# Reordering the start-up work of the first attention body: query-weight product, modulation products, gate products and first normalisation

A Trainium2 kernel in raw Bass, reviewed for correctness before it was run.

## The reference

~~~python
import numpy as np
import jax
import jax.numpy as jnp
def _softmax(x, axis=-1):
    return jax.nn.softmax(x, axis=axis)
def _gelu(x):
    return jax.nn.gelu(x, approximate=True)
def _silu(x):
    return jax.nn.silu(x)
def _sigmoid(x):
    return jax.nn.sigmoid(x)
def _layernorm(x, axis=-1, eps=1e-05):
    m = jnp.mean(x, axis=axis, keepdims=True)
    v = jnp.var(x, axis=axis, keepdims=True)
    return (x - m) / jnp.sqrt(v + eps)
def _scatter_add(tgt, idx, src, axis=0):
    return tgt.at[idx].add(src)
def _segment_sum(src, seg, n):
    return jax.ops.segment_sum(src, seg, n)
kernel_name = 'mk_adaln_d1_jaxref_r8_e26deb'
def setup_inputs(seed: int=0):
    np.random.seed(seed)
    _w = jnp.asarray
    def _L0_attn_setup():
        import jax, jax.numpy as jnp
        import numpy as np
        DIM = 256
        HEADS = 16
        HEAD_DIM = DIM // HEADS
        KVC = 64
        QC = 128
        B, S = (2, 256)
        ROPE_BASE = 10000.0
        def apply_rope(x):
            b, s, h, d = x.shape
            half = d // 2
            inv_freq = 1.0 / ROPE_BASE ** (jnp.arange(0, d, 2, dtype=jnp.float32) / d)
            ang = jnp.arange(s, dtype=jnp.float32)[:, None] * inv_freq[None, :]
            cos = jnp.cos(ang)[None, :, None, :].astype(x.dtype)
            sin = jnp.sin(ang)[None, :, None, :].astype(x.dtype)
            xs = x.reshape(b, s, h, half, 2)
            x0, x1 = (xs[..., 0], xs[..., 1])
            r0 = x0 * cos - x1 * sin
            r1 = x1 * cos + x0 * sin
            return jnp.stack([r0, r1], axis=-1).reshape(b, s, h, d)
        key = jax.random.key(seed)
        ks = jax.random.split(key, 9)
        def w(k, shape):
            fan_in = shape[0]
            return jax.random.normal(k, shape, dtype=jnp.float32) / np.sqrt(fan_in)
        return {'x': jax.random.normal(ks[0], (B, S, DIM), dtype=jnp.float32), 'w_kv_down': w(ks[1], (DIM, KVC)), 'w_kv_up_k': w(ks[2], (KVC, HEADS * HEAD_DIM)), 'w_kv_up_v': w(ks[3], (KVC, HEADS * HEAD_DIM)), 'w_q_down': w(ks[4], (DIM, QC)), 'w_q_up': w(ks[5], (QC, HEADS * HEAD_DIM)), 'w_k_rope': w(ks[6], (DIM, HEAD_DIM)), 'w_q_rope': w(ks[7], (DIM, HEAD_DIM)), 'w_out': w(ks[8], (HEADS * HEAD_DIM, DIM))}
    _L0_attn_in = _L0_attn_setup()
    def _L0_ffn_setup():
        import jax, jax.numpy as jnp
        import numpy as np
        B, S, D, H = (4, 256, 256, 1024)
        def fwht(x):
            orig_shape = x.shape
            n = orig_shape[-1]
            x = x.reshape(-1, n)
            h = 1
            while h < n:
                xb = x.reshape(-1, n // (2 * h), 2, h)
                a = xb[:, :, 0, :]
                b = xb[:, :, 1, :]
                x = jnp.stack([a + b, a - b], axis=2).reshape(-1, n)
                h *= 2
            scale = jnp.asarray(1.0 / np.sqrt(n), dtype=x.dtype)
            return (x * scale).reshape(orig_shape)
        key = jax.random.key(seed)
        kx, k1, k2, k3 = jax.random.split(key, 4)
        x = jax.random.normal(kx, (B, S, D), dtype=jnp.float32)
        W1 = jax.random.normal(k1, (H, D), dtype=jnp.float32) * (1.0 / np.sqrt(D))
        W2 = jax.random.normal(k2, (D, H), dtype=jnp.float32) * (1.0 / np.sqrt(H))
        W3 = jax.random.normal(k3, (H, D), dtype=jnp.float32) * (1.0 / np.sqrt(D))
        return {'x': x, 'W1': W1, 'W2': W2, 'W3': W3}
    _L0_ffn_in = _L0_ffn_setup()
    _L0_c = _w((lambda *s: np.random.randn(*s).astype(np.float32) * 0.05)(8, 256))
    _L0_wmod = _w((lambda *s: np.random.randn(*s).astype(np.float32) * 0.05)(256, 6 * 256) * 256 ** (-0.5))
    _d = {'L0_attn_x': _L0_attn_in['x'], 'L0_attn_w_kv_down': _L0_attn_in['w_kv_down'], 'L0_attn_w_kv_up_k': _L0_attn_in['w_kv_up_k'], 'L0_attn_w_kv_up_v': _L0_attn_in['w_kv_up_v'], 'L0_attn_w_q_down': _L0_attn_in['w_q_down'], 'L0_attn_w_q_up': _L0_attn_in['w_q_up'], 'L0_attn_w_k_rope': _L0_attn_in['w_k_rope'], 'L0_attn_w_q_rope': _L0_attn_in['w_q_rope'], 'L0_attn_w_out': _L0_attn_in['w_out'], 'L0_ffn_W1': _L0_ffn_in['W1'], 'L0_ffn_W2': _L0_ffn_in['W2'], 'L0_ffn_W3': _L0_ffn_in['W3'], 'L0_c': _L0_c, 'L0_wmod': _L0_wmod}
    _x0 = _d['L0_attn_x']
    _d['L0_attn_x'] = jax.random.normal(jax.random.fold_in(jax.random.key(seed), 1), (8, 512, 256), dtype=_x0.dtype)
    del _x0
    return _d
def reference(L0_attn_x, L0_attn_w_kv_down, L0_attn_w_kv_up_k, L0_attn_w_kv_up_v, L0_attn_w_q_down, L0_attn_w_q_up, L0_attn_w_k_rope, L0_attn_w_q_rope, L0_attn_w_out, L0_ffn_W1, L0_ffn_W2, L0_ffn_W3, L0_c, L0_wmod):
    def _L0_attn_ref(x, w_kv_down, w_kv_up_k, w_kv_up_v, w_q_down, w_q_up, w_k_rope, w_q_rope, w_out):
        import jax, jax.numpy as jnp
        import numpy as np
        DIM = 256
        HEADS = 16
        HEAD_DIM = DIM // HEADS
        KVC = 64
        QC = 128
        B, S = (2, 256)
        ROPE_BASE = 10000.0
        def apply_rope(x):
            b, s, h, d = x.shape
            half = d // 2
            inv_freq = 1.0 / ROPE_BASE ** (jnp.arange(0, d, 2, dtype=jnp.float32) / d)
            ang = jnp.arange(s, dtype=jnp.float32)[:, None] * inv_freq[None, :]
            cos = jnp.cos(ang)[None, :, None, :].astype(x.dtype)
            sin = jnp.sin(ang)[None, :, None, :].astype(x.dtype)
            xs = x.reshape(b, s, h, half, 2)
            x0, x1 = (xs[..., 0], xs[..., 1])
            r0 = x0 * cos - x1 * sin
            r1 = x1 * cos + x0 * sin
            return jnp.stack([r0, r1], axis=-1).reshape(b, s, h, d)
        b, s, _ = x.shape
        kv_latent = x @ w_kv_down
        k_c = (kv_latent @ w_kv_up_k).reshape(b, s, HEADS, HEAD_DIM)
        v_c = (kv_latent @ w_kv_up_v).reshape(b, s, HEADS, HEAD_DIM)
        k_r = jnp.broadcast_to((x @ w_k_rope)[:, :, None, :], (b, s, HEADS, HEAD_DIM))
        k_r = apply_rope(k_r)
        k = jnp.concatenate([k_c, k_r], axis=-1)
        q_c = (x @ w_q_down @ w_q_up).reshape(b, s, HEADS, HEAD_DIM)
        q_r = jnp.broadcast_to((x @ w_q_rope)[:, :, None, :], (b, s, HEADS, HEAD_DIM))
        q_r = apply_rope(q_r)
        q = jnp.concatenate([q_c, q_r], axis=-1)
        scale = 1.0 / np.sqrt(2 * HEAD_DIM)
        scores = jnp.einsum('bqhd,bkhd->bhqk', q, k) * scale
        attn = jax.nn.softmax(scores, axis=-1)
        out = jnp.einsum('bhqk,bkhd->bqhd', attn, v_c).reshape(b, s, HEADS * HEAD_DIM)
        return out @ w_out
    def _L0_ffn_ref(x, W1, W2, W3):
        import jax, jax.numpy as jnp
        import numpy as np
        B, S, D, H = (4, 256, 256, 1024)
        def fwht(x):
            orig_shape = x.shape
            n = orig_shape[-1]
            x = x.reshape(-1, n)
            h = 1
            while h < n:
                xb = x.reshape(-1, n // (2 * h), 2, h)
                a = xb[:, :, 0, :]
                b = xb[:, :, 1, :]
                x = jnp.stack([a + b, a - b], axis=2).reshape(-1, n)
                h *= 2
            scale = jnp.asarray(1.0 / np.sqrt(n), dtype=x.dtype)
            return (x * scale).reshape(orig_shape)
        up_gate = jnp.einsum('bsd,hd->bsh', x, W1)
        up_lin = jnp.einsum('bsd,hd->bsh', x, W3)
        hidden = jax.nn.silu(up_gate) * up_lin
        hidden = fwht(hidden)
        out = jnp.einsum('bsh,dh->bsd', hidden, W2)
        return out
    x = L0_attn_x
    mod = (_silu(L0_c) @ L0_wmod).reshape(L0_c.shape[0], 6, 1, -1)
    sa, ca, ga, sb, cb, gb = (mod[:, 0], mod[:, 1], mod[:, 2], mod[:, 3], mod[:, 4], mod[:, 5])
    ga = (2 * (ga >= 0) - 1) * jnp.maximum(jnp.abs(ga), 0.25)
    gb = (2 * (gb >= 0) - 1) * jnp.maximum(jnp.abs(gb), 0.25)
    h = _layernorm(x, axis=-1) * (1 + ca) + sa
    x = x + ga * _L0_attn_ref(h, L0_attn_w_kv_down, L0_attn_w_kv_up_k, L0_attn_w_kv_up_v, L0_attn_w_q_down, L0_attn_w_q_up, L0_attn_w_k_rope, L0_attn_w_q_rope, L0_attn_w_out)
    h = _layernorm(x, axis=-1) * (1 + cb) + sb
    x = x + gb * _L0_ffn_ref(h, L0_ffn_W1, L0_ffn_W2, L0_ffn_W3)
    return x
_drawn_inputs = setup_inputs
def setup_inputs(seed=0):
    import zlib
    import numpy as np
    out = dict(_drawn_inputs(seed))
    spreads = {}
    factors = {'L0_attn_w_k_rope': 4.194, 'L0_attn_w_q_rope': 4.242}
    for name, (base, spread) in spreads.items():
        noise = np.random.default_rng([zlib.crc32(name.encode()), seed]).standard_normal(out[name].shape)
        drawn = base * np.exp(spread * noise) if base else spread * noise
        out[name] = jnp.asarray(drawn.astype(out[name].dtype))
    for name, factor in factors.items():
        out[name] = (out[name] * factor).astype(out[name].dtype)
    return out
~~~

## The kernel before

This version passed the check below.

Parts that the change does not touch are left out, as marked.

~~~python
import concourse.bass as bass
from concourse import mybir
from contextlib import ExitStack
def adaln_block(nc, x_in, first_in, wmod, wq_in, wb_in, w1t, w3t, w2t, trig_in, hada_in, out):
    f32 = mybir.dt.float32
    f32r = mybir.dt.float32r
    ALU = mybir.AluOpType
    ACT = mybir.ActivationFunctionType
    AX = mybir.AxisListType
    P = 128
    B, S, D = x_in.shape
    TT = S // P
    DT = D // P
    HD = trig_in.shape[0] // 4
    HEADS = D // HD
    LAT = P - trig_in.shape[0]
    HID = w1t.shape[1]
    HT = HID // P
    J = 4
    NG = HEADS // J
    STEPS = NG * TT
    LEAD = 6
    PART = 2 * HD
    MROW = 3 * PART
    SCALE = float(1.0 / (2 * HD) ** 0.5)
    EPS = 1e-5
    TILES = J * STEPS
    STACK_DMAS = 3 + 6
    LOADED = 16 * STACK_DMAS
    FW = HT * D // S
    MAXB, SCB, PVB, MISC = 0, 3, 6, 7
    GB, UB, OB = 0, 2, 4
    ctx = ExitStack()
    sem = lambda name: ctx.enter_context(nc.semaphore(name))
    sb = lambda name, shape, dt=f32: ctx.enter_context(nc.sbuf_tensor(name, shape, dt))
    flat = lambda t: t.rearrange("p a s -> p (a s)")
    with ctx:
        ps = ctx.enter_context(nc.psum_tensor("ps", [P, 8, 512], f32))
        inv_dram = nc.dram_tensor("inv_dram", (2 * J, S), f32, kind="Internal").ap()
        gates_dram = nc.dram_tensor("gates_dram", (B, 2 * D), f32, kind="Internal").ap()
# ... lines 41 to 51 left out
        Q_LO, Q_HI, K_HI, K_LO = range(4)
# ... lines 53 to 61 left out
        QS = J * S // P
# ... lines 63 to 73 left out
        def layer(*tensors):
            with ExitStack() as region:
                return [region.enter_context(nc.sbuf_tensor(*tensor)) for tensor in tensors]
# ... lines 77 to 86 left out
        _, wmod_sb, wq_raw, wb_raw, _, hid_lo = layer(
            ("places_0_to_2", [P, (NG - 1) * J * 2 * S], f32), ("wmod_sb", [P, DT, 6 * D + 2 * D], f32),
            ("wq_raw", [P, 2 * D], f32), ("wb_raw", [P, 4 * D], f32), ("rest_of_probs", [P, 2 * J * S - 6 * D], f32),
            ("hid_lo", [P, HT, S], f32r))
        first_in_sb, wmod_a, wmod_b, w_in, trig_in_sb = (sem(n) for n in ("first_in_sb", "wmod_a", "wmod_b", "w_in", "trig_in_sb"))
        x_first, x_second, x_rest = sem("x_first"), sem("x_second"), sem("x_rest")
        silu_c = sem("silu_c")
        mod_psum, mod_sb = sem("mod_psum"), sem("mod_sb")
        wq_psum, w_hi_done, w_lo_done, wq_lo_done = (sem(n) for n in ("wq_psum", "w_hi_done", "w_lo_done", "wq_lo_done"))
        gate_psum, gate_step, gate_sb, gates_sent = (sem(n) for n in ("gate_psum", "gate_step", "gate_sb", "gates_sent"))
        consts, ones_set = sem("consts"), sem("ones_set")
        stats_done, aggr_done, eps_added, rstd_done = (sem(n) for n in ("stats_done", "aggr_done", "eps_added", "rstd_done"))
        centred, xn_done, mod_copied = sem("centred"), sem("xn_done"), sem("mod_copied")
        h_ready, h_hi_done, h_lo_done = sem("h_ready"), sem("h_hi_done"), sem("h_lo_done")
        max_full, max_free = sem("max_full"), sem("max_free")
# ... lines 102 to 123 left out
        TASKS = [
# ... lines 125 to 130 left out
        FIRST, SECOND = ("ln", "nxt"), ("cur", "ln", "nxt")
        MIDDLE, LAST = ("prev", "cur", "ln", "nxt"), ("prev", "cur", "ln", "ffn")
        class Body:
            def __init__(self, b, kinds, normalised=None):
                self.b, self.kinds = b, kinds
                self.prev, self.cur, self.nxt, self.ffn = (k in kinds for k in ("prev", "cur", "nxt", "ffn"))
                self.normalised = normalised or (b + 2, 0)
                self.tasks = [t for t in TASKS if t[2] in kinds]
            def at(self, step):
                return [t[1] for t in self.tasks if t[0] == step]
            def used(self, name):
                uses = lambda kinds: sum(t[2] in kinds for t in TASKS)
                here = [t[1] for t in self.tasks].index(name)
                if self.kinds == FIRST:
                    return here
                if self.kinds == SECOND:
                    return uses(FIRST) + here
                return self.b * uses(MIDDLE) + (uses(FIRST) + uses(SECOND) - uses(MIDDLE) + here)
        def bank_read(name, n):
            if name == "kvrope":
# ... lines 151 to 158 left out
        def task_before(k, name):
# ... lines 160 to 162 left out
            if at:
                return here[at - 1]
            if k.kinds == FIRST:
                return None
            kinds = {SECOND: FIRST, MIDDLE: SECOND, LAST: MIDDLE}[k.kinds]
            before = [t for t in TASKS if t[2] in kinds][-1]
            return before[1], sequence[before[2]] - 1
        def on(engine, body):
            body(Body(-1, FIRST))
            body(Body(0, SECOND))
            with engine.Fori(1, B - 2) as b:
# ... lines 174 to 186 left out
        def on2(engine, body):
            body(0, True)
            with engine.Fori(1, B - 1) as b:
                body(b, True)
            body(B - 1, False)
        def wait(engine, semaphore, value):
# ... lines 193 to 202 left out
        TAIL_OUT_AT = HT - 2
        NORMALISE_AT = [(7, 0), (7, 2), (8, 0), (8, 2), (11, 0)]
        block = ctx.enter_context(nc.Block())
        @block.sync
        def _(sp):
# ... lines 208 to 210 left out
            sp.dma_start(wmod_sb[:, :, 0:2 * D], wmod_rows[:, :, 0:2 * D]).then_inc(wmod_a, 16)
            sp.dma_start(wq_raw[:, :], wq_in).then_inc(w_in, 16)
            sp.dma_start(wb_raw[:, :], wb_in).then_inc(w_in, 16)
            sp.dma_start(trig[LAT:P, :], trig_in).then_inc(trig_in_sb, 16)
            sp.dma_start(wmod_sb[:, :, 2 * D:6 * D], wmod_rows[:, :, 2 * D:6 * D]).then_inc(wmod_b, 16)
# ... lines 216 to 307 left out
                load_gate(b, 1)
                pieces = 1 if b < B - 1 else 2
                for i in range(pieces):
                    tiles = slice(i * TT // pieces, (i + 1) * TT // pieces)
                    sp.wait_ge(res_done, TT * b + tiles.stop)
                    sp.dma_start(out[b].rearrange("(t p) d -> p t d", p=P)[:, tiles, :], x[:, b, tiles, :]).then_inc(stored, 16)
            sp.wait_ge(stored, 16 * (B + 1))
        @block.tensor
        def _(pe):
            def modulation(bank, chunks):
                for i, chunk in enumerate(chunks):
                    for t in range(DT):
                        col = chunk * D + t * P
                        for kt in range(DT):
                            last = nc.tensor.matmul(ps[:, bank, (i * DT + t) * B:(i * DT + t + 1) * B],
                                                    wmod_sb[:, kt, col:col + P], silu_ct[:, kt, :],
                                                    start=kt == 0, stop=kt == DT - 1)
                last.then_inc(mod_psum, 1)
            pe.wait_ge(silu_c, 1)
            pe.wait_ge(wmod_a, 16)
            modulation(MISC, (0, 1))
            pe.wait_ge(w_in, 32)
            for t in range(DT):
                last = nc.tensor.matmul(ps[:, PVB, t * D:(t + 1) * D], wq_raw[:, t * P:(t + 1) * P],
                                        wq_raw[:, D:2 * D], start=True, stop=True)
            last.then_inc(wq_psum, 1)
            def later_modulation():
                pe.wait_ge(wmod_b, 16)
                modulation(SCB, (3, 4))
            def raw_gates():
                for i, chunk in enumerate((2, 5)):
                    for kt in range(DT):
                        last = nc.tensor.matmul(ps[0:B, SCB + 1, i * D:(i + 1) * D], silu_ct[:, kt, :],
                                                wmod_sb[:, kt, chunk * D:(chunk + 1) * D],
                                                start=kt == 0, stop=kt == DT - 1)
                last.then_inc(gate_psum, 1)
            def product(dst, pairs, n_terms, start=True):
                for i, (a, b) in enumerate(pairs):
                    last = nc.tensor.matmul(dst, a, b, start=start and i == 0, stop=i == n_terms - 1)
                return last
            def transposed(bank, n):
                for t in range(TT):
                    last = nc.tensor.transpose(ps[:, bank, t * P:(t + 1) * P], xn[:, t, n * P:(n + 1) * P], ident)
                return last
            def project_out(bank, n):
                for i in range(2):
                    tokens = slice((2 * n + i) * P, (2 * n + i + 1) * P)
                    pairs = [(a[:, kt, tokens], w[:, 2 + kt, :])
                             for a, w in terms_of((attn_hi, attn_lo), (wb_hi, wb_lo)) for kt in range(DT)]
                    last = product(ps[:, bank, i * D:(i + 1) * D], pairs, len(pairs))
                return last
            def prob_v(b, s):
                pg, pt = divmod(s, TT)
# ... lines 361 to 364 left out
                for j in range(J):
                    last = nc.tensor.matmul(ps[2 * HD * j:2 * HD * (j + 1), PVB, :],
                                            v_ones[:, pt, J * pg + j, :, :].rearrange("p d o -> p (d o)"),
                                            probs[:, s % 2, j, :], start=pt == 0, stop=pt == TT - 1)
                last.then_inc(pv_done, 1)
            def task(k, name):
                bank = MISC
                before = task_before(k, name)
                if before:
# ... lines 374 to 376 left out
                if name[:2] == "hT":
                    wait(pe, xn_done, 2 * (k.b + 2))
                    last = transposed(bank, n)
                elif name == "kvrope":
                    wait(pe, h_hi_done, DT * (k.b + 2))
                    wait(pe, h_lo_done, DT * (k.b + 2))
                    pairs = [(w[:, t, :], h[:, t, :]) for w, h in terms_of((wkr_hi, wkr_lo), (h_hi, h_lo)) for t in range(DT)]
                    last = product(ps[:, bank, :], pairs, len(pairs))
                elif name[0] == "q":
                    pairs = [(w[:, t, n * P:(n + 1) * P], h[:, t, :])
                             for w, h in terms_of((wq_hi, wq_lo), (h_hi, h_lo)) for t in range(DT)]
                    last = product(ps[:, bank, :], pairs, len(pairs))
                elif name[0] == "k":
                    wait(pe, kv_lo_done, k.b + 2)
                    cols = slice(n * P, (n + 1) * P)
                    last = product(ps[:, bank, :], [(wb_hi[:, 0, cols], kv[:, :]), (wb_lo[0:LAT, 0, cols], kv[0:LAT, :])], 2)
                elif name[0] == "v":
                    for i in range(2):
                        tokens = slice((2 * n + i) * P, (2 * n + i + 1) * P)
                        last = product(ps[:, bank, i * D:(i + 1) * D],
                                       [(kv[:, tokens], wb_hi[:, 1, :]), (kv[0:LAT, tokens], wb_lo[0:LAT, 1, :])], 2)
                elif name[:4] == "maxT":
                    nb = k.b + 1 if n == 0 else k.b
                    wait(pe, max_free, TILES * nb + J * TT * (n + 1))
                    for t in range(TT):
                        last = nc.tensor.transpose(ps[0:J, bank, t * P:(t + 1) * P], maxima[n % 2][:, t, :], ident)
                elif name[:2] == "fw":
                    pe.wait_ge(w_loaded[2], 16)
                    last = nc.tensor.matmul(ps[:, bank, :], hada[:, :], w2_raw[:, :, :].rearrange("p t d -> p (t d)")[:, n * S:(n + 1) * S],
                                            start=True, stop=True)
                else:
                    wait(pe, attn_lo_done, DT * k.b)
                    last = project_out(bank, n)
                last.then_inc(misc_full, 1)
            def body(k):
                if k.kinds == SECOND:
                    pe.wait_ge(ones_set, NG)
                    pe.wait_ge(consts, 2)
                    pe.wait_ge(mod_sb, 4)
                    pe.wait_ge(gate_sb, 1)
                for s in range(STEPS):
                    g, kt = divmod(s, TT)
                    ahead = max_at(k, s)
                    if k.kinds == FIRST and s == 0:
                        pe.wait_ge(mod_sb, 2)
                    if k.kinds == FIRST and s == 3:
                        pe.wait_ge(w_hi_done, 3)
                        pe.wait_ge(w_lo_done, 2)
                        pe.wait_ge(wq_lo_done, 1)
                    if k.kinds == FIRST and s == 2:
                        later_modulation()
                    if k.kinds == FIRST and s == 5:
                        raw_gates()
                    def max_tile(j):
                        n, mg, qt = ahead
                        if qt == 0 and j == 0:
                            wait(pe, stack_loaded[mg], LOADED * (n + 1))
                        at = J * (TT * mg + qt) + j
                        tile = TILES * n + at
                        wait(pe, max_free, tile + (1 - max_ago[at]))
                        nc.tensor.matmul(ps[:, MAXB + max_turn[at], :], stack[mg][0:MROW, j, 0, qt * P:(qt + 1) * P],
                                         stack[mg][0:MROW, j, 1, :], start=True, stop=True).then_inc(max_full, 1)
                    def score_tile(j):
                        if kt == 0 and j == 0:
                            wait(pe, max_loaded, 16 * (NG * k.b + g + 1))
                        at = J * s + j
                        wait(pe, exp_done, TILES * k.b + (at + 1 - sc_ago[at]))
                        nc.tensor.matmul(ps[:, SCB + sc_turn[at], :], stack[g][0:MROW + 1, j, 1, kt * P:(kt + 1) * P],
                                         stack[g][0:MROW + 1, j, 0, :], start=True, stop=True).then_inc(sc_full, 1)
                    for j, tile in ((0, max_tile), (0, score_tile), (1, max_tile), (1, score_tile), (2, max_tile),
                                    (2, score_tile), (3, max_tile), (3, score_tile)):
# ... lines 448 to 457 left out
            def body2(b, nxt):
# ... lines 459 to 462 left out
                for m in range(HT):
# ... lines 464 to 475 left out
                    if first_body and m == TAIL_OUT_AT:
# ... lines 477 to 479 left out
                        pe.wait_ge(pv_copied, NG * B)
                        for i, bank in enumerate((MISC, PVB)):
                            project_out(bank, i).then_inc(tail_full, 1)
                    if m == transpose_at(first_body) and nxt:
# ... lines 484 to 489 left out
                    pe.wait_ge(w2_split, DT)
                wait(pe, h_ready, DT * (n + 2) if nxt else DT * (n + 1))
                wait(pe, out_free, TT * b)
                for m in range(HT):
                    wait(pe, hid_hi_done, HT * b + m + 1)
                    wait(pe, hid_lo_done, HT * b + m + 1)
                    for t in range(TT):
                        rows = slice(t * P, (t + 1) * P)
                        for i, (h, w) in enumerate(terms_of((hid_hi, hid_lo), (w2_hi, w2_lo))):
                            last = nc.tensor.matmul(ps[:, OB + t, 0:D], h[:, m, rows], w[:, m, :],
                                                    start=m == 0 and i == 0, stop=m == HT - 1 and i == 2)
                        if m == HT - 1:
                            last.then_inc(out_full, 1)
            on2(pe, body2)
        @block.scalar
        def _(act):
            act.wait_ge(first_in_sb, 16)
            nc.scalar.activation(silu_ct[:, :, :].rearrange("p t b -> p (t b)"), ct, ACT.Silu).then_inc(silu_c, 1)
            nc.scalar.copy(flat(wkr_hi[:, :, :]), wkr_raw).then_inc(w_hi_done, 1)
            act.wait_ge(w_in, 32)
            nc.scalar.copy(flat(wb_hi[:, :, :]), wb_raw[:, :]).then_inc(w_hi_done, 1)
            act.wait_ge(wq_psum, 1)
            nc.scalar.copy(flat(wq_hi[:, :, :]), ps[:, PVB, :]).then_inc(w_hi_done, 1)
            def modulate(n, i, bank):
                if i == 0:
                    wait(act, mod_copied, n + 1)
                nc.scalar.activation(h_raw[:, i, :], ps[:, bank, :], ACT.Identity,
                                     scale=mod_now[:, 2 + i:3 + i], bias=mod_now[:, i:i + 1]).then_inc(h_ready, 1)
            def h_hi_part(n, i):
                wait(act, h_ready, DT * n + i + 1)
                nc.scalar.copy(h_hi[:, i, :], h_raw[:, i, :]).then_inc(h_hi_done, 1)
            def copy_pv(n, g):
                wait(act, pv_done, STEPS * n + TT * (g + 1))
                wait(act, pv_parted, 32 * (NG * n + g))
                nc.scalar.copy(pv_sb[:, :], ps[:, PVB, :]).then_inc(pv_copied, 1)
            def attn_hi_part(n, i):
                wait(act, norm_done, DT * n + i + 1)
                wait(act, y_gated_done, 2 * n)
                nc.scalar.copy(attn_hi[:, i, :], attn[:, i, :]).then_inc(attn_hi_done, 1)
            def body(k):
                for s in range(STEPS):
                    for j in range(J):
                        if s % TT == 0 and j == J - 1:
                            if s == 0 and k.prev:
                                copy_pv(k.b - 1, NG - 1)
                            elif s and k.cur:
                                copy_pv(k.b, s // TT - 1)
                        if (s, j) == (7, 0) and k.prev:
                            attn_hi_part(k.b - 1, 1)
                        if (s, j) == (15, 2) and k.cur:
                            attn_hi_part(k.b, 0)
                        if j == J // 2:
                            for name in k.at(s):
                                read_task(k, name)
                        if s in (1, 2) and j == 0:
                            h_hi_part(k.b + 1, s - 1)
                        if k.cur:
                            exponentials(k, s, j)
            def exponentials(k, s, j):
                wait(act, sc_full, TILES * k.b + J * s + j + 1)
                if j == 0:
                    wait(act, pv_done, STEPS * k.b + s - 1)
                nc.scalar.activation(probs[:, s % 2, j, :], ps[:, SCB + sc_turn[J * s + j], :], ACT.Exp, scale=SCALE).then_inc(exp_done, 1)
            def read_task(k, name):
                bank = MISC
                n = int(name[-1]) if name[-1].isdigit() else 0
                if name[:2] == "hT":
# ... lines 557 to 562 left out
                elif name == "kvrope":
                    wait(act, v_evac, 2 * (k.b + 1))
                    wait(act, misc_full, k.used(name) + 1)
                    nc.scalar.copy(kv[0:LAT, :], ps[0:LAT, bank, :]).then_inc(kv_hi_done, 1)
                elif name[0] in "qk":
                    wait(act, stack_loaded[2 * n + 1], LOADED * (k.b + 1))
                    wait(act, misc_full, k.used(name) + 1)
                    nc.scalar.copy(parts[:, n, Q_HI if name[0] == "q" else K_HI, :], ps[:, bank, :]).then_inc(hi_done, 1)
                elif name[0] == "v":
                    wait(act, v_ready, NG * (k.b + 1))
                    wait(act, misc_full, k.used(name) + 1)
                    nc.scalar.copy(v_new[:, 2 * n:2 * n + 2, :], ps[:, bank, :].rearrange("p (t d) -> p t d", t=2)).then_inc(v_evac, 1)
                elif name[:4] == "maxT":
                    nb = k.b + 1 if n == 0 else k.b
# ... lines 577 to 585 left out
            def body2(b, nxt):
                first_body = isinstance(b, int) and b == 0
                for m in range(HT + 1):
# ... lines 589 to 592 left out
                    if m >= 1:
                        wait(act, hid_done, HT * b + m)
                        nc.scalar.copy(hid_hi[:, m - 1, :], hid[:, (m - 1) % 2, :]).then_inc(hid_hi_done, 1)
                    if first_body and m == 4:
                        attn_hi_part(B - 1, 1)
                    if first_body and m in (1, 2):
                        half = slice((m - 1) * HT // 2, m * HT // 2)
                        act.wait_ge(fw_stage, 6)
                        nc.scalar.copy(w2_hi[:, half, :], w2_raw[:, half, :]).then_inc(w2_hi_done, 1)
                    if m == transpose_at(first_body) + 1 and nxt:
                        n = b + (B + 1)
# ... lines 604 to 617 left out
        def _(dve):
            def statistics(n, at, t):
                nc.vector.bn_stats(stats[:, t, :], x[:, at, t, :]).then_inc(stats_done, 1)
            def aggregates(n, n_mod=None):
                wait(dve, stats_done, TT * (n + 1))
                if n_mod is not None:
                    at, part = n_mod
                    nc.vector.tensor_copy(mod_now[:, :], mod_t[:, at, 4 * part:4 * part + 4]).then_inc(mod_copied, 1)
                for t in range(TT):
                    nc.vector.bn_aggr(mean_var[:, t, :], stats[:, t, :]).then_inc(aggr_done, 1)
            nc.vector.memset(eps_c[:, :], EPS)
            nc.vector.memset(half_c[:, :], -0.5).then_inc(consts, 1)
            for g in range(2):
                nc.vector.memset(stack[g][MROW:MROW + 1, :, 1, :].bitcast(f32), 1.0).then_inc(ones_set, 1)
            dve.wait_ge(x_first, 16)
            for t in range(TT):
                statistics(0, 0, t)
            aggregates(0)
            def modulation(half, bank):
                dve.wait_ge(mod_psum, half + 1)
                modp = ps[:, bank, 0:4 * B].rearrange("p (i b) -> p b i", b=B)
                for i in range(2):
                    nc.vector.tensor_scalar(mod_t[:, :, 4 * half + 2 * i:4 * half + 2 * i + 2], modp[:, :, 2 * i:2 * i + 2],
                                            float(i), None, ALU.add).then_inc(mod_sb, 1)
            modulation(0, MISC)
            dve.wait_ge(mod_sb, 2)
            nc.vector.tensor_copy(mod_now[:, :], mod_t[:, 0, 0:4]).then_inc(mod_copied, 1)
            dve.wait_ge(rstd_done, 1)
            for t in range(TT):
                last = nc.vector.tensor_scalar(xn[:, t, :], x[:, 0, t, :], mean_var[:, t, 0:1],
                                               rstd[:, t:t + 1], ALU.subtract, ALU.mult)
                if t % 2:
                    last.then_inc(xn_done, 1)
            dve.wait_ge(w_hi_done, 3)
            nc.vector.tensor_tensor(flat(wq_lo[:, :, :]), ps[:, PVB, :], flat(wq_hi[:, :, :]).bitcast(f32), ALU.subtract).then_inc(wq_lo_done, 1)
            nc.vector.memset(stack[2][MROW:MROW + 1, :, 1, :].bitcast(f32), 1.0).then_inc(ones_set, 1)
            def guarded_gates():
                dve.wait_ge(gate_psum, 1)
                gate_in = ps[0:B, SCB + 1, :]
                nc.vector.tensor_scalar(gate_sign, gate_in, 0.0, 2.0, ALU.is_ge, ALU.mult).then_inc(gate_step, 1)
                dve.wait_ge(gate_step, 1)
                nc.vector.tensor_scalar(gate_sign, gate_sign, -1.0, None, ALU.add).then_inc(gate_step, 1)
                dve.wait_ge(gate_step, 2)
                nc.vector.tensor_tensor(gate_row, gate_in, gate_sign, ALU.mult).then_inc(gate_step, 1)
                dve.wait_ge(gate_step, 3)
                nc.vector.scalar_tensor_tensor(out=gate_row, in0=gate_row, scalar=0.25, in1=gate_sign,
                                               op0=ALU.max, op1=ALU.mult).then_inc(gate_sb, 1)
                nc.vector.memset(stack[3][MROW:MROW + 1, :, 1, :].bitcast(f32), 1.0).then_inc(ones_set, 1)
            def layer_norm(n, at, part, t):
                if t < TT:
                    if t == 0:
                        wait(dve, h_ready, DT * n)
                    statistics(n, at, t)
                else:
                    aggregates(n, (at, part))
            def invert_sums(n, i):
                wait(dve, pv_parted, 32 * (NG * n + 2 * i + 2))
                nc.vector.reciprocal(sums[:, :, :], sums[:, :, :]).then_inc(recip_done, 1)
            def normalise_attn(n, i):
                wait(dve, inv_loaded, 16 * (DT * n + i + 1))
                nc.vector.tensor_tensor(attn[:, i, :], attn[:, i, :], inv[:, i, :], ALU.mult).then_inc(norm_done, 1)
            def gate_attn(n, i, bank):
                if i == 0:
                    wait(dve, gate_loaded, 16 * (n + 1))
                ga = gate_now[:, :].rearrange("p (o d) -> p o d", o=1).to_broadcast([P, 2, D])
                nc.vector.tensor_tensor(y_gated[:, 2 * i:2 * i + 2, :], ps[:, bank, :].rearrange("p (t d) -> p t d", t=2),
                                        ga, ALU.mult).then_inc(y_gated_done, 1)
            def butterfly(stage):
                h = 1 << stage
                src, dst = (w2_mix, w2_raw) if stage % 2 == 0 else (w2_raw, w2_mix)
                a, c = (v[:, :, :].rearrange("p (n two h) d -> p n two (h d)", two=2, h=h) for v in (src, dst))
                dve.wait_ge(*((fw_stage, 2 * stage) if stage else (fw_scaled, FW)))
                nc.vector.tensor_tensor(c[:, :, 0, :], a[:, :, 0, :], a[:, :, 1, :], ALU.add).then_inc(fw_stage, 1)
                nc.vector.tensor_tensor(c[:, :, 1, :], a[:, :, 0, :], a[:, :, 1, :], ALU.subtract).then_inc(fw_stage, 1)
            def body(k):
                for s in range(STEPS):
                    if k.kinds == FIRST and s == 2:
                        modulation(1, SCB)
                    if k.kinds == FIRST and s == 7:
                        guarded_gates()
                    for j in range(J):
                        if j == J - 1:
                            for name in k.at(s):
                                read_task(k, name)
                        if max_at(k, s):
                            reduce_max(*max_at(k, s), j)
                        if k.nxt and (s, j) in NORMALISE_AT:
                            t = NORMALISE_AT.index((s, j))
                            if t == 0 and k.kinds == FIRST:
                                dve.wait_ge(x_second, 16)
                            if t == 0 and k.kinds == SECOND:
                                dve.wait_ge(x_rest, 16 * (B - 1))
                            layer_norm(k.b + 2, *k.normalised, t)
                        if (s, j) == (2, 0) and k.prev:
                            invert_sums(k.b - 1, 1)
                        if (s, j) == (5, 0) and k.prev:
                            normalise_attn(k.b - 1, 1)
                        if (s, j) == (11, 2) and k.cur:
                            invert_sums(k.b, 0)
                        if (s, j) == (13, 1) and k.cur:
# ... lines 718 to 725 left out
                    if k.ffn and s in (12, 13):
# ... lines 727 to 730 left out
                        dve.wait_ge(w1_hi_done, s - 11)
                        nc.vector.tensor_tensor(w1_lo[:, s - 12, :], w1_raw[:, s - 12, :], w1_hi[:, s - 12, :].bitcast(f32), ALU.subtract).then_inc(w1_split, 1)
            def reduce_max(n, mg, qt, j):
                at = J * (TT * mg + qt) + j
# ... lines 735 to 737 left out
            def read_task(k, name):
                bank = MISC
                n = int(name[-1]) if name[-1].isdigit() else 0
                if name == "kvrope":
                    wait(dve, rlo_done, k.b + 1)
                    wait(dve, misc_full, k.used(name) + 1)
                    if k.kinds == FIRST:
                        dve.wait_ge(trig_in_sb, 16)
                    nc.vector.tensor_tensor(rope_c[0:PART, :], ps[LAT:LAT + PART, bank, :], trig[LAT:LAT + PART, :], ALU.mult).then_inc(rope_mul, 1)
                    wait(dve, kv_hi_done, k.b + 2)
                    nc.vector.tensor_tensor(kv[LAT:P, :], ps[0:LAT, bank, :], kv[0:LAT, :].bitcast(f32), ALU.subtract).then_inc(kv_lo_done, 1)
                    nc.vector.tensor_tensor(rope_s[:, :], ps[LAT + PART:P, bank, :], trig[LAT + PART:P, :], ALU.mult).then_inc(rope_mul, 1)
                elif name[:3] == "out":
# ... lines 751 to 754 left out
                elif name[0] in "qk":
# ... lines 756 to 758 left out
                    wait(dve, hi_done, 4 * (k.b + 1) + order + 1)
                    nc.vector.tensor_tensor(lo, ps[:, bank, :], hi.bitcast(f32), ALU.subtract).then_inc(lo_done, 1)
            on(dve, body)
            def body2(b, nxt):
                first_body = isinstance(b, int) and b == 0
                for m in range(HT + 1):
                    if first_body and m == TAIL_OUT_AT + 1:
                        for i, bank in enumerate((MISC, PVB)):
                            dve.wait_ge(tail_full, i + 1)
                            gate_attn(B - 1, i, bank)
# ... lines 769 to 773 left out
                    if m >= 1:
                        wait(dve, hid_hi_done, HT * b + m)
                        nc.vector.tensor_tensor(hid_lo[:, m - 1, :], hid[:, (m - 1) % 2, :],
                                                hid_hi[:, m - 1, :].bitcast(f32), ALU.subtract).then_inc(hid_lo_done, 1)
                    if first_body and m == 0:
                        butterfly(2)
# ... lines 780 to 783 left out
                    if first_body and m == 4:
                        dve.wait_ge(w2_hi_done, 2)
                        half = slice(HT // 2, HT)
                        nc.vector.tensor_tensor(w2_lo[:, half, :], w2_raw[:, half, :], w2_hi[:, half, :].bitcast(f32), ALU.subtract).then_inc(w2_split, 1)
                    if nxt and m == 0:
                        if not first_body:
# ... lines 790 to 802 left out
        def _(pool):
# ... lines 804 to 811 left out
            def normalise(n, at):
                wait(pool, rstd_done, n + 1)
                for i in range(2):
                    tiles = slice(2 * i, 2 * i + 2)
                    nc.gpsimd.tensor_tensor(xn[:, tiles, :], x[:, at, tiles, :],
                                            mean_var[:, tiles, 0:1].to_broadcast([P, 2, D]), ALU.subtract).then_inc(centred, 1)
                    wait(pool, centred, 2 * (n - 1) + (i + 1))
                    nc.gpsimd.tensor_tensor(xn[:, tiles, :], xn[:, tiles, :],
                                            rstd[:, tiles].rearrange("p (t o) -> p t o", o=1).to_broadcast([P, 2, D]), ALU.mult).then_inc(xn_done, 1)
            def h_lo_parts(n):
                for i in range(DT):
                    wait(pool, h_hi_done, DT * n + i + 1)
                    nc.gpsimd.tensor_tensor(h_lo[:, i, :], h_raw[:, i, :], h_hi[:, i, :].bitcast(f32), ALU.subtract).then_inc(h_lo_done, 1)
            def attn_lo_part(n, i):
                wait(pool, attn_hi_done, DT * n + i + 1)
                wait(pool, y_gated_done, 2 * n)
                nc.gpsimd.tensor_tensor(attn_lo[:, i, :], attn[:, i, :], attn_hi[:, i, :].bitcast(f32), ALU.subtract).then_inc(attn_lo_done, 1)
            def add_attention(n, i):
                wait(pool, y_gated_done, 2 * n + i + 1)
# ... lines 831 to 833 left out
            for i, (lo, raw, hi) in enumerate(((wkr_lo, wkr_raw, wkr_hi), (wb_lo, wb_raw[:, :], wb_hi))):
                pool.wait_ge(w_hi_done, i + 1)
                nc.gpsimd.tensor_tensor(flat(lo[:, :, :]), raw, flat(hi[:, :, :]).bitcast(f32), ALU.subtract).then_inc(w_lo_done, 1)
            def copy_v(n, g, waits):
                wait(pool, v_evac, 2 * (n + 1))
# ... lines 839 to 843 left out
            def body(k):
# ... lines 845 to 847 left out
                if k.nxt:
# ... lines 849 to 854 left out
                    wait(pool, rope_added, k.b + 2)
                    nc.gpsimd.tensor_tensor(r_lo[:, :], turned, r_hi[:, :].bitcast(f32), ALU.subtract).then_inc(rlo_done, 1)
                if k.prev:
                    attn_lo_part(k.b - 1, 1)
# ... lines 859 to 861 left out
                if k.ffn:
                    for i in range(DT):
                        pool.wait_ge(w3_hi_done, i + 1)
                        nc.gpsimd.tensor_tensor(w3_lo[:, i, :], w3_raw[:, i, :], w3_hi[:, i, :].bitcast(f32), ALU.subtract).then_inc(w3_split, 1)
                if k.prev:
                    for i in range(2):
# ... lines 868 to 874 left out
            def body2(b, nxt):
# ... lines 876 to 880 left out
                if first_body:
                    attn_lo_part(B - 1, 1)
                    pool.wait_ge(w2_hi_done, 1)
                    half = slice(0, HT // 2)
                    nc.gpsimd.tensor_tensor(w2_lo[:, half, :], w2_raw[:, half, :], w2_hi[:, half, :].bitcast(f32), ALU.subtract).then_inc(w2_split, 1)
                    for i in range(2):
                        add_attention(B - 1, i)
# ... lines 888 to 895 left out
def kernel(**inputs):
# ... lines 897 to 900 left out
    S, HD = arr["L0_attn_x"].shape[1], arr["L0_attn_w_k_rope"].shape[1]
# ... lines 902 to 907 left out
    sign = np.tile(np.array([-1.0, 1.0], np.float32), HD // 2)[:, None]
# ... lines 909 to 912 left out
    J = 4
# ... lines 914 to 932 left out
    for name, a in data.items():
        a = np.ascontiguousarray(a)
        arrays[name] = a
        args.append(nc.dram_tensor(name, a.shape, mybir.dt.from_np(a.dtype), kind="ExternalInput").ap())
    args.append(nc.dram_tensor("out", data["x_in"].shape, mybir.dt.float32, kind="ExternalOutput").ap())
# ... lines 938 to 940 left out
~~~

## The change

The change shortens the path to the first transposes by taking work off the front of the tensor, scalar and vector queues. The product that forms the query weights, with its high and low split, moves into steps 2 and 3 of the first body, just ahead of the query projections that need it. The vector engine normalises the first tokens before it evacuates the first modulation chunks. The second pair of modulation chunks is computed at step 6 and evacuated at step 7 together with the gates.

~~~diff
--- before.py
+++ after.py
@@ -325,13 +325,14 @@
                 last.then_inc(mod_psum, 1)
             pe.wait_ge(silu_c, 1)
             pe.wait_ge(wmod_a, 16)
             modulation(MISC, (0, 1))
-            pe.wait_ge(w_in, 32)
-            for t in range(DT):
-                last = nc.tensor.matmul(ps[:, PVB, t * D:(t + 1) * D], wq_raw[:, t * P:(t + 1) * P],
-                                        wq_raw[:, D:2 * D], start=True, stop=True)
-            last.then_inc(wq_psum, 1)
+            def query_weights():
+                pe.wait_ge(w_in, 32)
+                for t in range(DT):
+                    last = nc.tensor.matmul(ps[:, PVB, t * D:(t + 1) * D], wq_raw[:, t * P:(t + 1) * P],
+                                            wq_raw[:, D:2 * D], start=True, stop=True)
+                last.then_inc(wq_psum, 1)
             def later_modulation():
                 pe.wait_ge(wmod_b, 16)
                 modulation(SCB, (3, 4))
             def raw_gates():
@@ -418,13 +419,16 @@
                     g, kt = divmod(s, TT)
                     ahead = max_at(k, s)
                     if k.kinds == FIRST and s == 0:
                         pe.wait_ge(mod_sb, 2)
+                    if k.kinds == FIRST and s == 2:
+                        query_weights()
                     if k.kinds == FIRST and s == 3:
-                        pe.wait_ge(w_hi_done, 3)
+                        pe.wait_ge(w_hi_done, 2)
                         pe.wait_ge(w_lo_done, 2)
+                    if k.kinds == FIRST and s == 4:
                         pe.wait_ge(wq_lo_done, 1)
-                    if k.kinds == FIRST and s == 2:
+                    if k.kinds == FIRST and s == 6:
                         later_modulation()
                     if k.kinds == FIRST and s == 5:
                         raw_gates()
                     def max_tile(j):
@@ -507,10 +511,8 @@
             nc.scalar.activation(silu_ct[:, :, :].rearrange("p t b -> p (t b)"), ct, ACT.Silu).then_inc(silu_c, 1)
             nc.scalar.copy(flat(wkr_hi[:, :, :]), wkr_raw).then_inc(w_hi_done, 1)
             act.wait_ge(w_in, 32)
             nc.scalar.copy(flat(wb_hi[:, :, :]), wb_raw[:, :]).then_inc(w_hi_done, 1)
-            act.wait_ge(wq_psum, 1)
-            nc.scalar.copy(flat(wq_hi[:, :, :]), ps[:, PVB, :]).then_inc(w_hi_done, 1)
             def modulate(n, i, bank):
                 if i == 0:
                     wait(act, mod_copied, n + 1)
                 nc.scalar.activation(h_raw[:, i, :], ps[:, bank, :], ACT.Identity,
@@ -527,8 +529,11 @@
                 wait(act, y_gated_done, 2 * n)
                 nc.scalar.copy(attn_hi[:, i, :], attn[:, i, :]).then_inc(attn_hi_done, 1)
             def body(k):
                 for s in range(STEPS):
+                    if k.kinds == FIRST and s == 3:
+                        act.wait_ge(wq_psum, 1)
+                        nc.scalar.copy(flat(wq_hi[:, :, :]), ps[:, PVB, :]).then_inc(w_hi_done, 1)
                     for j in range(J):
                         if s % TT == 0 and j == J - 1:
                             if s == 0 and k.prev:
                                 copy_pv(k.b - 1, NG - 1)
@@ -638,19 +643,17 @@
                 modp = ps[:, bank, 0:4 * B].rearrange("p (i b) -> p b i", b=B)
                 for i in range(2):
                     nc.vector.tensor_scalar(mod_t[:, :, 4 * half + 2 * i:4 * half + 2 * i + 2], modp[:, :, 2 * i:2 * i + 2],
                                             float(i), None, ALU.add).then_inc(mod_sb, 1)
-            modulation(0, MISC)
-            dve.wait_ge(mod_sb, 2)
-            nc.vector.tensor_copy(mod_now[:, :], mod_t[:, 0, 0:4]).then_inc(mod_copied, 1)
             dve.wait_ge(rstd_done, 1)
             for t in range(TT):
                 last = nc.vector.tensor_scalar(xn[:, t, :], x[:, 0, t, :], mean_var[:, t, 0:1],
                                                rstd[:, t:t + 1], ALU.subtract, ALU.mult)
                 if t % 2:
                     last.then_inc(xn_done, 1)
-            dve.wait_ge(w_hi_done, 3)
-            nc.vector.tensor_tensor(flat(wq_lo[:, :, :]), ps[:, PVB, :], flat(wq_hi[:, :, :]).bitcast(f32), ALU.subtract).then_inc(wq_lo_done, 1)
+            modulation(0, MISC)
+            dve.wait_ge(mod_sb, 2)
+            nc.vector.tensor_copy(mod_now[:, :], mod_t[:, 0, 0:4]).then_inc(mod_copied, 1)
             nc.vector.memset(stack[2][MROW:MROW + 1, :, 1, :].bitcast(f32), 1.0).then_inc(ones_set, 1)
             def guarded_gates():
                 dve.wait_ge(gate_psum, 1)
                 gate_in = ps[0:B, SCB + 1, :]
@@ -690,11 +693,13 @@
                 nc.vector.tensor_tensor(c[:, :, 0, :], a[:, :, 0, :], a[:, :, 1, :], ALU.add).then_inc(fw_stage, 1)
                 nc.vector.tensor_tensor(c[:, :, 1, :], a[:, :, 0, :], a[:, :, 1, :], ALU.subtract).then_inc(fw_stage, 1)
             def body(k):
                 for s in range(STEPS):
-                    if k.kinds == FIRST and s == 2:
+                    if k.kinds == FIRST and s == 3:
+                        dve.wait_ge(w_hi_done, 3)
+                        nc.vector.tensor_tensor(flat(wq_lo[:, :, :]), ps[:, PVB, :], flat(wq_hi[:, :, :]).bitcast(f32), ALU.subtract).then_inc(wq_lo_done, 1)
+                    if k.kinds == FIRST and s == 7:
                         modulation(1, SCB)
-                    if k.kinds == FIRST and s == 7:
                         guarded_gates()
                     for j in range(J):
                         if j == J - 1:
                             for name in k.at(s):
~~~

## The check

The check is the build for the chip, then a run in the instruction-level simulator with its race detector on. The run must end, and the outputs must be finite and agree with the reference within bounds. The ways it can end:

A. it passes
B. a data race: two accesses to the same memory (SBUF, PSUM or DRAM) that nothing orders, a PSUM bank conflict among them
C. a semaphore race: a wait that different increments can meet, or an increment or clear that is not ordered with a wait and can change what the wait sees
D. deadlock or hang: instructions wait on each other for ever, whether the build finds the cycle, the simulator stops, or the run times out
E. NaN or inf turns up in an output or on the way
F. wrong values: finite, but they differ from the reference by more than the check allows
G. a read of memory that was never written or still holds another tile's data, or an access out of bounds
H. the build refuses the kernel: no space, an operand or instruction that the hardware rules do not allow, or a check of the builder such as low-precision accumulation
I. the chip stops the program with an error

## The review, before the run

With B=8, S=512, D=256 and HD=16, the constants are TT=4, DT=2, NG=4, STEPS=16. The FIRST body has no score tiles, so banks SCB and SCB+1 are free for modulation and gates.

**Query weights in PVB (bank 6).** The tensor engine writes at step 2 after `pe.wait_ge(w_in, 32)`. The scalar engine reads at step 3 after `act.wait_ge(wq_psum, 1)`. The vector engine reads after `dve.wait_ge(w_hi_done, 3)`, so the two reads cannot collide. The tensor engine waits for `wq_lo_done` at step 4, which covers both readers before a later `prob_v` writes the bank. It also covers `wq_hi` through the chain `w_hi_done` 3 to `wq_lo_done`. Safe.

**`w_hi_done` lowered to 2 at step 3.** The increments are wkr, wb, wq, all from the scalar engine in order. A value of 2 covers `wkr_hi` and `wb_hi`. The old wait at step 3 and the new `wq_lo_done` wait at step 4 suggest that kvrope runs at 3 and q0 no earlier than 4. The list of tasks is not shown.

**Cycles.** The scalar engine's step 3 needs the tensor engine's step 2, which needs hT0 drained and hT1 issued. Those need `mod_copied` and `xn_done`, both produced before the vector engine's body. The vector engine's step 3 needs the scalar engine's step 3. The tensor engine's step 4 needs the vector engine's step 3. The vector engine's step 7 needs the tensor engine's steps 5 and 6. No edge goes backwards.

**MISC (bank 7).** The first modulation is read by the vector engine later than before, but `pe.wait_ge(mod_sb, 2)` still guards the first transpose. `mod_psum` cannot reach 2 early, because the second increment follows that wait in the tensor queue. Totals of `mod_sb` 4, `ones_set` 4 and `gate_sb` 1 are unchanged.

**`wmod_sb` reuse.** It holds 4096 words per partition after three places of 4096, so it appears to share place 3 with `stack[3]`. The vector memset of `stack[3]` follows waits on `mod_psum` 2 and `gate_psum` 1, so both readers are done. The stack DMAs' waits are hidden; a small doubt remains there, as for the `stack[2]` memset, which no longer follows `w_hi_done` 3.

**`wmod_sb` loading: the place that deserves the least trust.** The matrix arrives in two DMAs. Columns `0:2 * D` signal `wmod_a`; columns `2 * D:6 * D` signal `wmod_b`. The tensor engine's only visible wait on `wmod_b` is `pe.wait_ge(wmod_b, 16)` inside `later_modulation`.

`raw_gates` has no wait of its own. It loops over `enumerate((2, 5))` and reads `wmod_sb[:, kt, chunk * D:(chunk + 1) * D]`, that is columns 512–767 and 1280–1535. Both ranges lie in the `wmod_b` load.

Before the change, `later_modulation` ran at step 2 and `raw_gates` at step 5, so the later call inherited the earlier wait. Now `raw_gates` still runs at step 5 and `later_modulation` at step 6. The textual order of the two `if` blocks does not help, since they fire on different trips.

Nothing else seen before step 5 supplies the edge. `silu_c`, `wmod_a`, `w_in`, `mod_sb`, `xn_done`, `h_hi_done`, `h_lo_done`, `w_hi_done`, `w_lo_done` and `wq_lo_done` all descend from other loads. `trig_in_sb` belongs to a DMA issued before `wmod_b`. The Trainium skill's page on DMA bandwidth and descriptors says that only the full semaphore count shows that data has landed, and that the same queue is no substitute for that wait, so queue order cannot stand in.

The DMA write of columns 512–1535 and the step-5 matmul reads are therefore unordered. About 2.9 MB is queued up to the end of that load, roughly 8 µs at HBM rate. Step 5 follows the layer norm, two transposes, kvrope and a projection. The bytes have probably landed by then, so the values may well be right. The race detector should still report the missing order. If the load were late, the read would meet unwritten SBUF.

**Numerics.** Arithmetic is unchanged.

A 4%, B 86%, C 2%, D 2%, E 2%, F 1%, G 3%, H 0%, I 0%.

Forecast: B

## The result

The version failed with a data race.

~~~text
RaceCondition: Single-core race (core 0)
READ(wmod_sb) without proper synchronization with prior op WRITE(wmod_sb) that updates wmod_b to 16, but this READ only waited on wmod_b >= 0. The prior op is SDMA packets on HWDGE queue of SP (qSPDynamicHW) engines 0,1,2,3,4,5,6,7,8,9,10,11,12,13,14,15 (#6 on engine 0).
Prior Instruction I-58 :  SP DMACopy out=[dt.float32@wmod_sb_set+512:[[4096, 128], [2048, 2], [1, 1024]]] in=[dt.float32@wmod_set+512:[[1536, 128], [196608, 2], [1, 1024]]] queue=qSPDynamicHW mode=Copy oob_is_err=True cce_op=AluOpType.bypass single_packet=False ant_dge_precooked=True  update:S[wmod_b]+=16
Current Instruction I-534 :  PE Matmult out=[dt.float32@ps_set+2048:[[4096, 8], [1, 256]]] in=[dt.float32@wmod_sb_set+512:[[4096, 128], [1, 256]], dt.float32@silu_ct_set:[[16, 128], [1, 8]]] start_tensor_calc=True stop_tensor_calc=False tile_size=(128, 32) tile_position=(0, 0) 
~~~

## The repair

A later version passed the same check. Against the failing version:

~~~diff
--- before.py
+++ after.py
@@ -330,18 +330,19 @@
                 pe.wait_ge(w_in, 32)
                 for t in range(DT):
                     last = nc.tensor.matmul(ps[:, PVB, t * D:(t + 1) * D], wq_raw[:, t * P:(t + 1) * P],
                                             wq_raw[:, D:2 * D], start=True, stop=True)
                 last.then_inc(wq_psum, 1)
             def later_modulation():
                 pe.wait_ge(wmod_b, 16)
                 modulation(SCB, (3, 4))
             def raw_gates():
+                pe.wait_ge(wmod_b, 16)
                 for i, chunk in enumerate((2, 5)):
                     for kt in range(DT):
                         last = nc.tensor.matmul(ps[0:B, SCB + 1, i * D:(i + 1) * D], silu_ct[:, kt, :],
                                                 wmod_sb[:, kt, chunk * D:(chunk + 1) * D],
                                                 start=kt == 0, stop=kt == DT - 1)
                 last.then_inc(gate_psum, 1)
             def product(dst, pairs, n_terms, start=True):
                 for i, (a, b) in enumerate(pairs):
                     last = nc.tensor.matmul(dst, a, b, start=start and i == 0, stop=i == n_terms - 1)
~~~

## Why

**The fault.** The modulation matrix is loaded in two DMAs. The second fills columns 512 to 1535 and signals `wmod_b`: `sp.dma_start(wmod_sb[:, :, 2 * D:6 * D], wmod_rows[:, :, 2 * D:6 * D]).then_inc(wmod_b, 16)`. In the failing version the only visible wait of the tensor engine on it is `pe.wait_ge(wmod_b, 16)` inside `later_modulation`.

`raw_gates` loops over `enumerate((2, 5))` and reads `wmod_sb[:, kt, chunk * D:(chunk + 1) * D]`. With D = 256 that is columns 512–767 and 1280–1535, all inside the second load. The function had no wait of its own.

Before the change, `later_modulation` ran at step 2 of the first body and `raw_gates` at step 5. The tensor engine had passed the wait three trips earlier, so the gates were ordered after the load by inheritance. The change replaces `if k.kinds == FIRST and s == 2:` with `if k.kinds == FIRST and s == 6:` in front of `later_modulation()`, and leaves `raw_gates()` at `s == 5`. In the text the `later_modulation()` block still stands above `raw_gates()`. The trip number decides, however, and the gates now go first.

**The message.** The fields of the two instructions match this account:

- The prior write starts at `wmod_sb_set+512` and covers `[1, 1024]` per row, which is columns `2 * D` to `6 * D`. It carries `update:S[wmod_b]+=16`.
- The read starts at `wmod_sb_set+512` with `[1, 256]`: chunk 2, `kt` equal to 0.
- Its output is `ps_set+2048` over 8 partitions. A bank has 512 words, so this is bank 4, `SCB + 1`, on B = 8 rows.
- `start_tensor_calc=True stop_tensor_calc=False` is the first of the two `kt` terms.

So the current instruction is the first matmul of `raw_gates`. The tool's "this READ only waited on wmod_b >= 0" means that the race detector found nothing that orders this read after the load.

**The repair.** The one added line, `pe.wait_ge(wmod_b, 16)` at the head of `raw_gates`, puts the wait in front of the first read. One DMA increments `wmod_b` in the lines shown, by 16, so reaching 16 means the whole load has landed. This is a cure, because the tensor engine now stops until the data is there. As far as this load goes, `raw_gates` also no longer depends on an earlier call of `later_modulation`.

The wait inside `later_modulation` is now already met when step 6 reaches it. It does no harm and still protects that function if the order changes again. The repair changes no other line, and the moved query-weight product, its split and the reordered first normalisation stay as the change left them, and the repaired version passed with them. They have nothing to do with this failure. Calling `later_modulation()` at step 5, before `raw_gates()`, would also supply the order for these reads (not run).

**Not settled.** The run stopped at the missing order. It does not show whether the load had finished in simulated time by step 5, nor whether the outputs would have been right. The lines left out were not needed to place the fault.

## On a chip

It could do harm: if the load were still in flight at step 5, the gate matmuls could read old SBUF bytes in place of the modulation matrix and give wrong gates without any error. The Trainium skill's page "DMA: Bandwidth & Descriptors" says that only a DMA's full semaphore count shows its data has landed, and the code has no such wait before the read. Whether the load would in fact be that late on a chip is not shown.

## The review in hindsight

The review named the fault and the letter. The deciding step was to ask of `raw_gates` which wait covers its own operands, and to find that it "has no wait of its own". It then compared trip numbers instead of text order: "Now `raw_gates` still runs at step 5 and `later_modulation` at step 6."

It closed the case by listing the other semaphores it could see before step 5 and finding that each descends from a different load. The tool's `wmod_b >= 0` agrees with that list.

One figure is looser than it looks. "About 2.9 MB is queued up to the end of that load" includes loads on lines left out; the printed ones come to about 2.5 MB (512 + 256 + 512 + 128 + 1024 KiB). The remark that the bytes "have probably landed by then" rests partly on that estimate, and no run settles it. The forecast did not depend on it.

## What to carry to other kernels

When a block that contains a wait is moved later, list every block it now follows and check whether any of them relied on that wait. Order such blocks first by the trip on which they fire; where their `if` stands in the loop body decides only within one trip. A helper that reads a DMA's destination is safer with its own wait on that DMA's full count, since a second wait on a value already reached does not change the result, provided the semaphore has not been cleared in between. Check also that no other DMA increments the same semaphore, or that the wait takes the total, as the wait for 32 on `w_in` does for its two loads.
